# A change to a kernel

A Trainium2 kernel in raw Bass for eight cores. Each change is traced through the code before it is run; then its result is given, and at the end why.

## The inputs

From the reference program:

~~~python
kernel_name = 'mk_decoder_postln_d1_seqx_r8_474e57'
~~~

The reference program's inputs, by name, type and shape, before any split over the cores:

~~~text
x: float32 [8, 128, 512]
ctx_4096: float32 [8, 128, 512]
L0_attn_Wq: float32 [512, 512]
L0_attn_Wk: float32 [512, 128]
L0_attn_Wv: float32 [512, 128]
L0_attn_Wo: float32 [512, 512]
L0_xattn_Wq: float32 [512, 4096]
L0_xattn_Wk: float32 [512, 512]
L0_xattn_Wv: float32 [512, 512]
L0_xattn_Wo: float32 [4096, 512]
L0_ffn_gate_w: float32 [8, 512]
L0_ffn_base_w: float32 [512, 512]
L0_ffn_base_b: float32 [512]
L0_ffn_lora_A: float32 [8, 16, 512]
L0_ffn_lora_B: float32 [8, 512, 16]
~~~

## The kernel

This version passes the check below. Parts that the changes do not touch are left out, as marked.

~~~python
from contextlib import ExitStack
import numpy as np
import concourse.bass as bass
from concourse import mybir
F32 = mybir.dt.float32
F32R = mybir.dt.float32r
BF16 = mybir.dt.bfloat16
U32 = mybir.dt.uint32
ALU = mybir.AluOpType
ACT = mybir.ActivationFunctionType
AX_X = mybir.AxisListType.X
NCORES = 8
P = 128
B, T, D = 8, 128, 512
C = D // P
H, KV, HD = 32, 8, 16
GS = H // KV
HALF = HD // 2
KD = KV * HD
SLOT = 4 * HD
PAIRS = H // 2
NS = KV
QUAD = 2 * HD
XH, XG, XD = 32, 4, 128
HB = 4
QBLOCKS = XH // HB
BLOCK_G = XH // XG // HB
NU = XH // 2
XSCALE = float(XD) ** -0.5
KEYS = 2 * T
E, R, TOPK = 8, 16, 2
ER = E * R
SCALING = 2.0
EPS = 1e-5
MASKED = -1e30
C_COS, C_SIN, C_NSIN, C_IOTA = 0, HD, HD + HALF, HD + 2 * HALF
C_N = C_IOTA + E
XK, XV = 0, 1
def q_block(b):
    return 2 + b if b < 2 else 2 * b + 1
def o_block(b):
    return 4 + 2 * b if b < QBLOCKS - 1 else 2 + 2 * QBLOCKS - 1
BASE = 2 + 2 * QBLOCKS
LORA = BASE + 1
NW = LORA + 1
AG = ER + E
RAWS, SPLITS = 4, 6
EARLY = 4
def decoder(nc, x, xt_in, context, sa_wq, sa_wkv, sa_wo, stream, lora, base_b, table, out):
    with ExitStack() as ctx:
        def sbuf(name, shape, dt=F32, scope=ctx):
            return scope.enter_context(nc.sbuf_tensor(name, shape, dt))
        def sem(name):
            return ctx.enter_context(nc.semaphore(name))
        bank = [ctx.enter_context(nc.psum_tensor(f"bank{i}", [P, 512], F32)) for i in range(8)]
# ... lines 56 to 65 left out
        stats = sbuf("stats", [P, 2, 6])
        meanvar = sbuf("meanvar", [P, 3, 2])
        rms = sbuf("rms", [P, 3, 3])
        squares = sbuf("squares", [P, 3])
        shift = sbuf("shift", [P, 1])
        eps = sbuf("eps", [P, 1])
        unread = sbuf("unread", [P, 5])
        raw = [sbuf(f"raw{i}", [P, C, D]) for i in range(RAWS)]
        wh = [sbuf(f"wh{i}", [P, C, D], F32R) for i in range(EARLY)]
        wl = [sbuf(f"wl{i}", [P, C, D], F32R) for i in range(EARLY)]
        cx_raw = sbuf("cx_raw", [P, C, T])
        cxh = sbuf("cxh", [P, C, T], F32R)
        cxl = sbuf("cxl", [P, C, T], F32R)
# ... lines 79 to 89 left out
        qpad = sbuf("qpad", [P, H, SLOT], F32R, sa)
        kpad = sbuf("kpad", [P, KV, 2, SLOT], F32R, sa)
        qt = sbuf("qt", [P, PAIRS, T], F32R, sa)
# ... lines 93 to 123 left out
        share = sbuf("share", [P, 4], F32, xa)
        gates = sbuf("gates", [P, TOPK + 1, E], F32, xa)
        xa.close()
        made, consts_in, x_in, wo_in, cx_in = (
            sem(n) for n in ("made", "consts_in", "x_in", "wo_in", "cx_in"))
        wkv_in = [sem(f"wkv_in{half}") for half in range(2)]
        wq_in = [sem(f"wq_in{part}") for part in range(3)]
        raw_in = [sem(f"raw_in{s}") for s in range(RAWS)]
        first_keys_in = sem("first_keys_in")
        bias_in, stored = sem("bias_in"), sem("stored")
        w_hi, w_hi_dve, w_split = sem("w_hi"), sem("w_hi_dve"), sem("w_split")
        xt_landed, kv_ready, q_ready = sem("xt_landed"), sem("kv_ready"), sem("q_ready")
        kt_zeroed = sem("kt_zeroed")
        roped_k, roped_q, v_copied = sem("roped_k"), sem("roped_q"), sem("v_copied")
        kt_ready, kt_copied, qt_ready, qt_copied = (sem(n) for n in ("kt_ready", "kt_copied", "qt_ready", "qt_copied"))
        s_ready, max_set, exp_done = (sem(n) for n in ("s_ready", "max_set", "exp_done"))
        pt_ready, pt_copied, sum_ready, at_ready = (sem(n) for n in ("pt_ready", "pt_copied", "sum_ready", "at_ready"))
        at_copied, proj_ready = sem("at_copied"), sem("proj_ready")
        cx_hi, cx_split = sem("cx_hi"), sem("cx_split")
        x1_ready, x1t_ready, x1_hi, x1_split = (sem(n) for n in ("x1_ready", "x1t_ready", "x1_hi", "x1_split"))
        k_done, k_copied, kx_ready, k_hi, k_split = (sem(n) for n in ("k_done", "k_copied", "kx_ready", "k_hi", "k_split"))
# ... lines 145 to 152 left out
        base_skip = sem("base_skip")
        ag_ready, top_set, top_exp, wlow_set = (sem(n) for n in ("ag_ready", "top_set", "top_exp", "wlow_set"))
        lw_ready, lw_copied, ff_ready, out_set = (sem(n) for n in ("lw_ready", "lw_copied", "ff_ready", "out_set"))
        var_ready, sd_ready, ff_done, left_set = (sem(n) for n in ("var_ready", "sd_ready", "ff_done", "left_set"))
        dve_chain = sem("dve_chain")
        block = ctx.enter_context(nc.Block())
        QB, KVB, QTB, KTB = (bank[0], bank[2]), bank[1], (bank[3], bank[7]), (bank[5], bank[6])
        SC, SUM, AT, WO_ACC = bank[0:3], bank[5], bank[6], bank[7]
        KB, VB, KXB, X1B = (bank[4], bank[0]), bank[1], bank[2], bank[3:5]
        XS, XPT, XO, XQT, XQ, XY = bank[0:2], bank[2:4], bank[4], bank[5], bank[6], bank[7]
        WARM_START, WARM_NORM = 10, 6
        X2B, FFB, AGB, LWB, IDLE = bank[0:2], bank[2:4], bank[4], bank[5], bank[6]
        def PT(w):
            return bank[3] if w == 0 or w % 2 else bank[4]
        def chunked(ap):
            return ap[:, :].rearrange("p (c n) -> p c n", c=C)
        def flat(ap):
            return ap.rearrange("p a b -> p (a b)")
        def raw_count(n):
            return 16 * (n // RAWS + 1)
        HALVES = [slice(a * (D // 2), (a + 1) * (D // 2)) for a in range(2)]
        def piece(tile, n, j):
            return tile[n % len(tile)][:, j, :]
        def base_rows(c):
            return raw[BASE % RAWS][:, c, :]
        def lora_rows():
            return flat(raw[LORA % RAWS][:])[:, 0:D]
        def gate_rows(c):
            return flat(raw[LORA % RAWS][:])[:, D + c * AG:D + (c + 1) * AG]
        PIECES = [(n, j) for n in range(BASE) for j in range(C)]
        DVE_PIECES = [(XK, C - 2), (XK, C - 1)] + [(n, j) for n in (XV, q_block(0)) for j in range(C)]
        ACT_PIECES = [piece for piece in PIECES if piece not in DVE_PIECES]
        def piece_no(n, j):
            return n * C + j + 1
        def HIGH_SET(n, j):
            if (n, j) in DVE_PIECES:
                return w_hi_dve, DVE_PIECES.index((n, j)) + 1
            return w_hi, ACT_PIECES.index((n, j)) + 1
        @block.sync
        def _(sp):
            sp.dma_start(xt[:], xt_in).then_inc(xt_landed, 16)
            for half in range(2):
                chunks = slice(half * C // 2, (half + 1) * C // 2)
                sp.dma_start(wkv[:, chunks, :], sa_wkv[:, chunks, :]).then_inc(wkv_in[half], 16)
            sp.dma_start(consts[:], table).then_inc(consts_in, 16)
            for half in range(2):
                chunks = slice(half * C // 2, (half + 1) * C // 2)
                sp.dma_start(wq[:, 0, chunks, :], sa_wq[0, :, chunks, :]).then_inc(wq_in[half], 16)
            sp.dma_start(wq[:, 1], sa_wq[1]).then_inc(wq_in[2], 16)
            sp.dma_start(cx_raw[:], context).then_inc(cx_in, 16)
            sp.dma_start(xin[:], x).then_inc(x_in, 16)
            for n in range(NW):
                if n >= RAWS:
                    sp.wait_ge(w_split, C * (n - RAWS + 1))
                if n == LORA:
                    sp.dma_start(flat(raw[n % RAWS][:])[:, 0:D + C * AG], lora).then_inc(raw_in[n % RAWS], 16)
                elif n == XK:
                    sp.dma_start(raw[n][:, 0:C // 2, :], stream[n][:, 0:C // 2, :]).then_inc(first_keys_in, 16)
                    sp.dma_start(raw[n][:, C // 2:, :], stream[n][:, C // 2:, :]).then_inc(raw_in[n], 16)
                else:
                    sp.dma_start(raw[n % RAWS][:], stream[n]).then_inc(raw_in[n % RAWS], 16)
                if n == XV:
                    sp.dma_start(wo[:], sa_wo).then_inc(wo_in, 16)
                if n == BASE:
                    sp.wait_ge(proj_ready, 1)
                    sp.dma_start(bias[:], base_b).then_inc(bias_in, 16)
            sp.wait_ge(left_set, 1)
            sp.dma_start(out[:, HALVES[0]], y[:, HALVES[0]]).then_inc(stored, 16)
            sp.wait_ge(stored, 32)
        @block.gpsimd
        def _(pool):
            pool.memset(ident[:], 0.0).then_inc(made, 1)
            pool.memset(maskb[:], 0.0).then_inc(made, 1)
            pool.wait_ge(made, 2)
            pool.affine_select(out=ident[:], in_=ident[:], compare_op=ALU.not_equal, fill=1.0, base=0,
                               pattern=[[-1, P]], channel_multiplier=1).then_inc(made, 1)
            pool.affine_select(out=maskb[:], in_=maskb[:], compare_op=ALU.is_ge, fill=MASKED, base=0,
                               pattern=[[-1, P]], channel_multiplier=1).then_inc(made, 1)
            pool.wait_ge(made, 4)
            pool.tensor_copy(identb[:], ident[:]).then_inc(made, 1)
            pool.memset(kpad[:, :, :, 3 * HD:].bitcast(F32), 0.0).then_inc(made, 1)
            pool.memset(qpad[:, :, 3 * HD:].bitcast(F32), 0.0).then_inc(made, 1)
            for side in (0, 2):
                pool.memset(vpad[:, :, side * HD:(side + 1) * HD], 0.0).then_inc(made, 1)
            for part in range(3):
                pool.memset(onepad[:, part * HD:(part + 1) * HD], float(part == 1)).then_inc(made, 1)
            pool.memset(ones[:], 1.0).then_inc(made, 1)
            pool.memset(eps[:], EPS).then_inc(made, 1)
            pool.wait_ge(cx_hi, 1)
            pool.tensor_tensor(cxl[:], cx_raw[:], cxh[:].bitcast(F32), ALU.subtract).then_inc(cx_split, 1)
            for n, j in PIECES:
                pool.wait_ge(*HIGH_SET(n, j))
                pool.tensor_tensor(piece(wl, n, j), piece(raw, n, j), piece(wh, n, j).bitcast(F32),
                                   ALU.subtract).then_inc(w_split, 1)
            pool.wait_ge(raw_in[BASE % RAWS], raw_count(BASE))
            for c in range(C):
                skip = base_rows(c)[:, c * P:(c + 1) * P]
                pool.tensor_tensor(skip, skip, ident[:], ALU.add).then_inc(base_skip, 1)
        @block.tensor
        def _(pe):
            def transpose_blocks(dst, srcs):
                for j, s in enumerate(srcs):
                    last = pe.transpose(dst[:, j * P:(j + 1) * P], s, ident[:])
                return last
            def passes(lh, ll, rh, rl):
                return [(ll, rh), (lh, rl), (lh, rh)]
            def run(o, ops, first=True, last=True):
                for i, (l, r) in enumerate(ops):
                    mm = pe.matmul(o, l, r, start=(first and i == 0), stop=(last and i == len(ops) - 1),
                                   skip_group_check=True)
                return mm
            def times_block(sh, sl, n, chunks=range(C)):
                ops = []
                for c in chunks:
                    ops += passes(sh[:, c, :], sl[:, c, :], wh[n % SPLITS][:, c, :], wl[n % SPLITS][:, c, :])
                return ops
            def warm_up(n, unread_bank=bank[4]):
                column, row = (nc.const_aps.tensor(1.0, [P, width], BF16) for width in (1, 512))
                for _ in range(n):
                    pe.matmul(unread_bank[0:1, :], column, row, start=True, stop=True)
            def project_kv():
                pe.wait_ge(xt_landed, 16)
                for c in range(C):
                    if c % (C // 2) == 0:
                        pe.wait_ge(wkv_in[c // (C // 2)], 16)
                    mm = pe.matmul(KVB[:, 0:2 * KD], xt[:, c, :], wkv[:, c, :], start=(c == 0), stop=(c == C - 1))
                mm.then_inc(kv_ready, 1)
            def project_q(a):
                if a == 1:
                    pe.wait_ge(wq_in[2], 16)
                for c in range(C):
                    if a == 0 and c % (C // 2) == 0:
                        pe.wait_ge(wq_in[c // (C // 2)], 16)
                    mm = pe.matmul(QB[a][:, 0:D // 2], xt[:, c, :], wq[:, a, c, :],
                                   start=(c == 0), stop=(c == C - 1))
                mm.then_inc(q_ready, 1)
            def add_x():
                pe.wait_ge(x_in, 16)
                pe.wait_ge(qt_copied, 4)
                pe.matmul(WO_ACC[:], ident[:], xin[:], start=True, stop=False, skip_group_check=True)
            def transpose_k(half):
                if half == 0:
                    pe.wait_ge(roped_k, 1)
                transpose_blocks(KTB[half], [flat(kpad[:, g]).bitcast(F32) for g in range(4 * half, 4 * half + 4)])\
                    .then_inc(kt_ready, 1)
            def transpose_q(part):
                pe.wait_ge(roped_q, part // 2 + 1)
                if part >= 2:
                    pe.wait_ge(qt_copied, part - 1)
                transpose_blocks(QTB[part % 2], [flat(qpad[:, 2 * j:2 * j + 2, :]).bitcast(F32)
                                                 for j in range(4 * part, 4 * part + 4)]).then_inc(qt_ready, 1)
            def scores(w):
                if w % 2 == 0:
                    pe.wait_ge(qt_copied, w // 2 + 1)
                if w % 4 == 0:
                    pe.wait_ge(kt_copied, 2 * (w // 4 + 1))
                if w == 1:
                    pe.wait_ge(v_copied, 1)
                if w == 2:
                    pe.wait_ge(roped_q, 2)
                if w >= 3:
                    pe.wait_ge(exp_done, w - 2)
                pe.matmul(SC[w % 3][:], identb[:], maskb[:].unsqueeze(1).to_broadcast([P, GS, T]),
                          start=True, stop=False, skip_group_check=True)
                for j in range(2):
                    mm = pe.matmul(SC[w % 3][:, 2 * j * T:2 * (j + 1) * T], qt[:, 2 * w + j, :], flat(kt[:, w]),
                                   start=False, stop=(j == 1), skip_group_check=True)
                mm.then_inc(s_ready, 1)
            def transpose_probs(w):
                pe.wait_ge(exp_done, w + 1)
                if w == 0:
                    pe.wait_ge(qt_copied, 3)
                elif w == 2:
                    pe.wait_ge(k_copied, 1)
                else:
                    pe.wait_ge(pt_copied, max(w - 1, 1))
                transpose_blocks(PT(w), [probs[:, w % 2, j, :] for j in range(GS)]).then_inc(pt_ready, 1)
            def by_quadrant(o, c, stationary):
                for e in range(2):
                    for quad in range(4):
                        w, i = 2 * c + quad // 2, 2 * (quad % 2) + e
                        mm = pe.matmul(o[quad * QUAD:(quad + 1) * QUAD, 0:T], stationary(w, (1 - e) * HD),
                                       pt[:, w % 4, i, :], start=(e == 0), stop=(e == 1), skip_group_check=True)
                return mm
            def weigh_values(c):
                pe.wait_ge(pt_copied, 2 * c + 2)
                if c == 0:
                    pe.wait_ge(kt_copied, 4)
                    pe.wait_ge(made, 12)
                else:
                    pe.wait_ge(at_copied, c)
                by_quadrant(SUM, c, lambda w, o: onepad[:, o:o + QUAD]).then_inc(sum_ready, 1)
                by_quadrant(AT, c, lambda w, o: vpad[:, w, o:o + QUAD]).then_inc(at_ready, 1)
            def project_out(c):
                pe.wait_ge(at_copied, c + 1)
                if c == 0:
                    pe.wait_ge(wo_in, 16)
                mm = pe.matmul(WO_ACC[:], attn_t[:, c, :], wo[:, c, :], start=False, stop=(c == C - 1),
                               skip_group_check=True)
                if c == C - 1:
                    mm.then_inc(proj_ready, 1)
            def project_keys(src, chunks=range(C)):
                for c in chunks:
                    if src == 0:
                        pe.wait_ge(cx_split, 1)
                        pe.wait_ge(w_split, piece_no(XK, c))
                    else:
                        pe.wait_ge(x1_split, 2)
                    mm = run(KB[src][:], times_block(*((cxh, cxl), (xth, xtl))[src], XK, (c,)), c == 0, c == C - 1)
                    if c == C - 1:
                        mm.then_inc(k_done, 1)
            def project_values(src, chunks=range(C)):
                for c in chunks:
                    if src == 0:
                        pe.wait_ge(exp_done, NS)
                        pe.wait_ge(w_split, piece_no(XV, c))
                    elif c == 0:
                        pe.wait_ge(v_split, 1)
                    mm = run(VB[:], times_block(*((cxh, cxl), (xth, xtl))[src], XV, (c,)), c == 0, c == C - 1)
                    if c == C - 1:
                        mm.then_inc(v_done, 1)
            def transpose_keys(src):
                pe.wait_ge(k_copied, src + 1)
                if src == 1:
                    pe.wait_ge(k_split, 1)
                transpose_blocks(KXB, [kraw[:, g * XD:(g + 1) * XD] for g in range(XG)]).then_inc(kx_ready, 1)
            def transpose_x1():
                for a in range(2):
                    pe.wait_ge(x1_ready, a + 1)
                    transpose_blocks(X1B[a], [x1[:, c * P:(c + 1) * P] for c in (2 * a, 2 * a + 1)]).then_inc(x1t_ready, 1)
            def project_queries(b, halves=(0, 1)):
                n = q_block(b)
                for half in halves:
                    pe.wait_ge(w_split, piece_no(n, 2 * half + 1))
                    if half == 0:
                        if b == 0:
                            pe.wait_ge(x1_split, 2)
                            pe.wait_ge(at_copied, C)
                        else:
                            pe.wait_ge(xq_copied, b)
                    mm = run(XQ[:], times_block(xth, xtl, n, range(2 * half, 2 * half + 2)), half == 0, half == 1)
                    if half == 1:
                        mm.then_inc(xq_done, 1)
            def transpose_queries(b):
                pe.wait_ge(xq_copied, b + 1)
                if b >= 1:
                    pe.wait_ge(xq_split, b)
                transpose_blocks(XQT, [qraw[:, j * XD:(j + 1) * XD] for j in range(HB)]).then_inc(xqt_ready, 1)
            def cross_scores(u):
# ... lines 402 to 410 left out
                for j in range(2):
                    h = 2 * (u % 2) + j
                    mm = run(XS[u % 2][:, j * KEYS:(j + 1) * KEYS],
                             passes(xqh[:, b % 2, h, :], xql[:, b % 2, h, :], kh[:, g, :], kl[:, g, :]))
                mm.then_inc(xs_done, 1)
            def cross_transpose(u):
                pe.wait_ge(xp_normed, u + 1)
                if u >= 2:
                    pe.wait_ge(xpt_split, u - 1)
                transpose_blocks(XPT[u % 2], [xp[:, u % 2, j, s * T:(s + 1) * T] for s in range(2) for j in range(2)])\
                    .then_inc(xpt_ready, 1)
            def cross_values(u):
                g = u // 2 // BLOCK_G
                pe.wait_ge(xpt_split, u + 1)
                if u >= 1:
                    pe.wait_ge(xo_split, u)
                ops = []
                for s in range(2):
                    ops += passes(vh[:, s, g, :], vl[:, s, g, :], xpth[:, u % 2, s, :], xptl[:, u % 2, s, :])
                run(XO[:, 0:2 * T], ops).then_inc(xo_ready, 1)
            def cross_out(u):
                n = o_block(u // 2)
                pe.wait_ge(xo_split, u + 1)
                if u % 2 == 0:
                    pe.wait_ge(w_split, piece_no(n, C - 1))
                ops = []
                for j in range(2):
                    cols, h = slice(j * T, (j + 1) * T), 2 * (u % 2) + j
                    ops += passes(xoh[:, u % 2, cols], xol[:, u % 2, cols],
                                  wh[n % SPLITS][:, h, :], wl[n % SPLITS][:, h, :])
                run(XY[:], ops, u == 0, u == NU - 1).then_inc(xout_done, 1)
            warm_up(WARM_START)
            project_kv()
            project_q(0)
            pe.wait_ge(made, 7)
            transpose_k(0)
            transpose_k(1)
            project_q(1)
            transpose_q(0)
            transpose_q(1)
            scores(0)
            scores(1)
            transpose_q(2)
            transpose_q(3)
            scores(2)
            project_keys(0, (0, 1))
            transpose_probs(0)
            scores(3)
            project_keys(0, (2, 3))
            transpose_probs(1)
            scores(4)
            add_x()
            for w in range(2, NS):
                transpose_probs(w)
                if w + 3 < NS:
                    scores(w + 3)
                if w % 2 == 0:
                    weigh_values(w // 2 - 1)
                elif w >= 5:
                    project_out(w // 2 - 2)
            weigh_values(C - 1)
            project_out(2)
            project_out(3)
            project_values(0, range(C - 1))
            transpose_keys(0)
            transpose_x1()
            project_values(0, (C - 1,))
            project_keys(1)
            project_queries(0)
            transpose_keys(1)
            project_values(1, (0,))
            transpose_queries(0)
            project_values(1, (1, 2, 3))
# ... lines 484 to 531 left out
        def _(act):
            pieces = iter(ACT_PIECES)
            def copy(o, i, scale=1.0):
                return act.activation(o, i, ACT.Copy, scale=scale)
            def weights_high(count):
                for _ in range(count):
                    n, j = next(pieces, (None, None))
                    if n is None:
                        return
                    if j == 0:
                        if n == XK:
                            act.wait_ge(first_keys_in, 16)
                        else:
                            act.wait_ge(raw_in[n % RAWS], raw_count(n))
                        if n == EARLY:
                            act.wait_ge(proj_ready, 1)
                        if n >= SPLITS:
                            act.wait_ge(*LAST_USE(n - SPLITS))
                    copy(piece(wh, n, j), piece(raw, n, j)).then_inc(w_hi, 1)
            def LAST_USE(n):
                if n == XK:
                    return k_done, 2
                if n == XV:
                    return v_done, 2
                for b in range(QBLOCKS):
                    if n == q_block(b):
                        return xq_done, b + 1
                    if n == o_block(b):
                        return xout_done, 2 * b + 2
            def exponentials(g):
                act.wait_ge(max_set, g + 1)
                if g >= 2:
                    act.wait_ge(pt_ready, g - 1)
                for i in range(GS):
                    last = act.activation(probs[:, g % 2, i, :], SC[g % 3][:, i * T:(i + 1) * T], ACT.Exp,
                                          bias=smax[:, g % 3, i:i + 1])
                last.then_inc(exp_done, 1)
            def keys_in_blocks(half):
                act.wait_ge(kt_ready, half + 1)
                for u in range(2):
                    rows = slice(u * SLOT, (u + 1) * SLOT)
                    copy(kt[rows, 4 * half:4 * half + 4, u, :],
                         KTB[half][rows, :].rearrange("p (g t) -> p g t", g=4)).then_inc(kt_copied, 1)
            def queries_scaled(part):
                act.wait_ge(qt_ready, part + 1)
                copy(qt[:, 4 * part:4 * part + 4, :], chunked(QTB[part % 2]), HD ** -0.5).then_inc(qt_copied, 1)
            def probs_copy(g):
                act.wait_ge(pt_ready, g + 1)
                if g >= 4:
                    act.wait_ge(at_ready, g // 2 - 1)
                copy(pt[:, g % 4], chunked(PT(g))).then_inc(pt_copied, 1)
            def keys_copy(src):
                act.wait_ge(k_done, src + 1)
                if src == 1:
                    act.wait_ge(kx_ready, 1)
                copy(kraw[:], KB[src][:]).then_inc(k_copied, 1)
            def keys_high(src):
                act.wait_ge(kx_ready, src + 1)
                copy(kh[:, :, src * T:(src + 1) * T], chunked(KXB)).then_inc(k_hi, 1)
            def values_high(src):
                act.wait_ge(v_done, src + 1)
                copy(vh[:, src], chunked(VB)).then_inc(v_hi, 1)
            def queries_copy(b):
                act.wait_ge(xq_done, b + 1)
                if b >= 1:
                    act.wait_ge(xqt_ready, b)
                copy(qraw[:], XQ[:], XSCALE).then_inc(xq_copied, 1)
            def queries_high(b):
                act.wait_ge(xqt_ready, b + 1)
                if b >= 2:
                    act.wait_ge(xs_done, 2 * (b - 1))
                copy(xqh[:, b % 2], chunked(XQT)).then_inc(xq_hi, 1)
            def cross_exp(u):
                act.wait_ge(xmax_set, u + 1)
                for j in range(2):
                    s = XS[u % 2][:, j * KEYS:(j + 1) * KEYS]
                    last = act.activation(s, s, ACT.Exp, bias=xmax[:, u % 2, j:j + 1],
                                          accum_out=xsum[:, u % 2, 0, j:j + 1])
                last.then_inc(xexp_done, 1)
            def cross_pt_high(u):
                act.wait_ge(xpt_ready, u + 1)
                if u >= 2:
                    act.wait_ge(xo_ready, u - 1)
                copy(xpth[:, u % 2], XPT[u % 2][:, :].rearrange("p (s n) -> p s n", s=2)).then_inc(xpt_hi, 1)
            brought = iter(range(5))
            def bring_table(function):
                i = next(brought)
                act.activation(unread[:, i:i + 1], eps[:], function)
            def deviation(k):
                act.wait_ge(var_ready, k + 1)
                act.activation(rms[:, k, 0:1], meanvar[:, k, 1:2], ACT.Sqrt, bias=eps[:]).then_inc(sd_ready, 1)
            def rows_high(banks, ready, done):
                for a in range(2):
                    act.wait_ge(ready, a + 1)
                    copy(xth[:, 2 * a:2 * a + 2, :], banks[a][:, 0:2 * T].rearrange("p (c n) -> p c n", c=2)).then_inc(done, 1)
            act.wait_ge(kt_zeroed, 2)
            keys_in_blocks(0)
            act.wait_ge(roped_k, 1)
            copy(vpad[:, :, HD:2 * HD], KVB[:, KD:2 * KD].rearrange("p (g d) -> p g d", g=KV)).then_inc(v_copied, 1)
            act.wait_ge(cx_in, 16)
            copy(cxh[:], cx_raw[:]).then_inc(cx_hi, 1)
            queries_scaled(0)
            queries_scaled(1)
            weights_high(2)
            exponentials(0)
            queries_scaled(2)
            queries_scaled(3)
            exponentials(1)
            keys_in_blocks(1)
            act.wait_ge(made, 14)
            for w in range(NS):
                probs_copy(w)
                if w + 2 < NS:
                    exponentials(w + 2)
                if w == 0:
                    keys_copy(0)
                if w == NS - 2:
                    bring_table(ACT.Sqrt)
            weights_high(2)
            weights_high(2)
            deviation(0)
            weights_high(2)
            rows_high(X1B, x1t_ready, x1_hi)
            bring_table(ACT.Exp)
            weights_high(2)
            values_high(0)
# ... lines 658 to 686 left out
            act.wait_ge(x2t_ready, 2)
            copy(x2t[:, 2:4, :], X2B[1][:, 0:2 * T].rearrange("p (c n) -> p c n", c=2)).then_inc(x2t_copied[1], 1)
            act.wait_ge(top_set, 1)
            act.activation(share[:, 1:2], share[:, 0:1], ACT.Exp).then_inc(top_exp, 1)
            bring_table(ACT.Sqrt)
            act.wait_ge(lw_ready, 1)
            copy(lw[:], LWB[:, 0:T]).then_inc(lw_copied, 1)
            deviation(2)
            act.wait_ge(ff_done, 1)
# ... lines 696 to 700 left out
        def _(dve):
            chain = [0]
            def link(ins):
                chain[0] += 1
                ins.then_inc(dve_chain, 1)
                dve.wait_ge(dve_chain, chain[0])
            def low(o, whole, high):
                return dve.tensor_tensor(o, whole, high.bitcast(F32), ALU.subtract)
            def rotate(src, heads, part):
                v = src.rearrange("p (h d) -> p h d", h=heads)
                r1, r2 = rot1[:, part, 0:heads, :], rot2[:, part, 0:heads, :]
                cos = consts[:, C_COS:C_COS + HD].unsqueeze(1).to_broadcast([P, heads, HD])
                nsin = consts[:, C_NSIN:C_NSIN + HALF].unsqueeze(1).to_broadcast([P, heads, HALF])
                sin = consts[:, C_SIN:C_SIN + HALF].unsqueeze(1).to_broadcast([P, heads, HALF])
                dve.tensor_tensor(r1, v, cos, ALU.mult)
                dve.tensor_tensor(r2[:, :, 0:HALF], v[:, :, HALF:], nsin, ALU.mult)
                link(dve.tensor_tensor(r2[:, :, HALF:], v[:, :, 0:HALF], sin, ALU.mult))
                link(dve.tensor_tensor(r1, r1, r2, ALU.add))
                return r1
            def rope_k():
                whole = rotate(KVB[:, 0:KD], KV, 2)
                for u in range(2):
                    last = dve.tensor_copy(kpad[:, :, u, 0:2 * HD].rearrange("p g (two d) -> p g two d", two=2),
                                           whole.unsqueeze(2).to_broadcast([P, KV, 2, HD]))
                link(last)
                low(kpad[:, :, :, 2 * HD:3 * HD], whole.unsqueeze(2).to_broadcast([P, KV, 2, HD]), kpad[:, :, :, 0:HD])\
                    .then_inc(roped_k, 1)
            def rope_q(a):
                whole = rotate(QB[a][:, 0:D // 2], H // 2, a)
                o = qpad[:, a * H // 2:(a + 1) * H // 2, :].rearrange("p h (four d) -> p h four d", four=4)
                link(dve.tensor_copy(o[:, :, 0:3:2, :], whole.unsqueeze(2).to_broadcast([P, H // 2, 2, HD])))
                low(o[:, :, 1, :], whole, o[:, :, 0, :]).then_inc(roped_q, 1)
            dve_pieces = iter(DVE_PIECES)
            def weight_high():
                n, j = next(dve_pieces)
                if j == 0 or n == XK:
                    dve.wait_ge(raw_in[n % RAWS], raw_count(n))
                dve.tensor_copy(piece(wh, n, j), piece(raw, n, j)).then_inc(w_hi_dve, 1)
            def negated_maximum(g):
                dve.wait_ge(s_ready, g + 1)
                if g >= 3:
                    dve.wait_ge(exp_done, g - 2)
                dve.tensor_reduce(smax[:, g % 3, :], chunked(SC[g % 3]), AX_X, ALU.max, negate=True).then_inc(max_set, 1)
            def attn_normalized(c):
                dve.wait_ge(sum_ready, c + 1)
                link(dve.reciprocal(share_of[:, c % 2, :], SUM[:, 0:T]))
                dve.wait_ge(at_ready, c + 1)
                dve.tensor_tensor(attn_t[:, c, :], AT[:, 0:T], share_of[:, c % 2, :], ALU.mult).then_inc(at_copied, 1)
# ... lines 749 to 763 left out
            def normalized(k, o, src):
                return dve.tensor_scalar(o, src, meanvar[:, k, 0:1], rms[:, k, 1:2], ALU.subtract, ALU.mult)
            def layer_norm(k, src, done):
                statistics(k, (src[:],))
                for a in range(2):
                    normalized(k, x1[:, HALVES[a]], src[:, HALVES[a]]).then_inc(done, 1)
            def rows_low(banks, high, done):
                for a in range(2):
                    dve.wait_ge(high, a + 1)
                    s = slice(2 * a, 2 * a + 2)
                    low(xtl[:, s, :], banks[a][:, 0:2 * T].rearrange("p (c n) -> p c n", c=2), xth[:, s, :]).then_inc(done, 1)
            def keys_low(src):
                dve.wait_ge(k_hi, src + 1)
                s = slice(src * T, (src + 1) * T)
                low(kl[:, :, s], chunked(KXB), kh[:, :, s]).then_inc(k_split, 1)
            def values_low(src):
                dve.wait_ge(v_hi, src + 1)
                low(vl[:, src], chunked(VB), vh[:, src]).then_inc(v_split, 1)
            def queries_low(b):
                dve.wait_ge(xq_hi, b + 1)
                low(xql[:, b % 2], chunked(XQT), xqh[:, b % 2]).then_inc(xq_split, 1)
            def cross_max(u):
                dve.wait_ge(xs_done, u + 1)
                if u >= 2:
                    dve.wait_ge(xexp_done, u - 1)
                dve.tensor_reduce(xmax[:, u % 2, :], XS[u % 2][:, :].rearrange("p (j k) -> p j k", j=2), AX_X, ALU.max,
                                  negate=True).then_inc(xmax_set, 1)
            def cross_norm(u):
                dve.wait_ge(xexp_done, u + 1)
                if u >= 2:
                    dve.wait_ge(xpt_ready, u - 1)
                link(dve.reciprocal(xsum[:, u % 2, 1, :], xsum[:, u % 2, 0, :]))
                for j in range(2):
                    last = dve.tensor_scalar(xp[:, u % 2, j, :], XS[u % 2][:, j * KEYS:(j + 1) * KEYS],
                                             xsum[:, u % 2, 1, j:j + 1], None, ALU.mult)
                last.then_inc(xp_normed, 1)
            def cross_pt_low(u):
                dve.wait_ge(xpt_hi, u + 1)
                low(xptl[:, u % 2], XPT[u % 2][:, :].rearrange("p (s n) -> p s n", s=2), xpth[:, u % 2]).then_inc(xpt_split, 1)
            def split_out(u):
                dve.wait_ge(xo_ready, u + 1)
                if u >= 2:
                    dve.wait_ge(xout_done, u - 1)
                link(dve.tensor_copy(xoh[:, u % 2], XO[:, 0:2 * T]))
                low(xol[:, u % 2], XO[:, 0:2 * T], xoh[:, u % 2]).then_inc(xo_split, 1)
            for u in range(2):
                dve.memset(kt[u * SLOT:(u + 1) * SLOT, :, 1 - u, :].bitcast(F32), 0.0).then_inc(kt_zeroed, 1)
            dve.wait_ge(consts_in, 16)
            dve.wait_ge(kv_ready, 1)
            rope_k()
            for a in range(2):
                dve.wait_ge(q_ready, a + 1)
                rope_q(a)
            negated_maximum(0)
            negated_maximum(1)
            weight_high()
            weight_high()
            for w in range(2, NS):
                negated_maximum(w)
                weight_high()
                if w % 2 == 0 and w >= 4:
                    attn_normalized(w // 2 - 2)
            weight_high()
            weight_high()
            attn_normalized(2)
            attn_normalized(3)
            dve.wait_ge(proj_ready, 1)
            layer_norm(0, WO_ACC, x1_ready)
            rows_low(X1B, x1_hi, x1_split)
            values_low(0)
            keys_low(0)
            keys_low(1)
# ... lines 836 to 858 left out
            link(dve.max(top[:], AGB[:, ER:AG]))
            dve.tensor_tensor(share[:, 0:1], top[:, 1:2], top[:, 0:1], ALU.subtract).then_inc(top_set, 1)
            link(dve.max_index(topi[:], top[:], AGB[:, ER:AG]))
            link(dve.tensor_copy(topf[:], topi[:, 0:TOPK]))
# ... lines 863 to 877 left out
def _rows_by_chunk(w):
    return np.ascontiguousarray(w.reshape(-1, P, w.shape[1]).transpose(1, 0, 2))
def _stream(wq, wk, wv, wo, base_w):
    blocks = {XK: _rows_by_chunk(wk), XV: _rows_by_chunk(wv), BASE: _rows_by_chunk(base_w.T)}
    for b in range(QBLOCKS):
        blocks[q_block(b)] = _rows_by_chunk(wq[:, b * HB * XD:(b + 1) * HB * XD])
        blocks[o_block(b)] = _rows_by_chunk(wo[b * HB * XD:(b + 1) * HB * XD, :])
    return np.stack([blocks[n] for n in range(LORA)])
def _table():
    inv = (1.0 / np.float32(500000.0) ** (np.arange(0, HD, 2, dtype=np.float32) / np.float32(HD))).astype(np.float32)
    angle = np.arange(T, dtype=np.float32)[:, None] * inv[None, :]
    cos, sin = np.cos(angle), np.sin(angle)
    iota = np.broadcast_to(np.arange(E, dtype=np.float32), (T, E))
    return np.ascontiguousarray(np.concatenate([cos, cos, sin, -sin, iota], axis=1).astype(np.float32))
def kernel(x, ctx_4096, L0_attn_Wq, L0_attn_Wk, L0_attn_Wv, L0_attn_Wo, L0_xattn_Wq, L0_xattn_Wk, L0_xattn_Wv,
# ... lines 893 to 895 left out
    x, context, wq, wk, wv, wo, xwq, xwk, xwv, xwo, gate, base, base_b, lora_a, lora_b = (np.asarray(a) for a in (
        x, ctx_4096, L0_attn_Wq, L0_attn_Wk, L0_attn_Wv, L0_attn_Wo, L0_xattn_Wq, L0_xattn_Wk, L0_xattn_Wv,
        L0_xattn_Wo, L0_ffn_gate_w, L0_ffn_base_w, L0_ffn_base_b, L0_ffn_lora_A, L0_ffn_lora_B))
# ... lines 899 to 912 left out
    args = [nc.dram_tensor(f"in_{n}", maps[0][n].shape, F32, kind="ExternalInput").ap()
            for n in ("x", "xt", "context", "wq", "wkv", "wo", "stream", "lora", "base_b", "table")]
    o = nc.dram_tensor("out", (T, D), F32, kind="ExternalOutput").ap()
# ... lines 916 to 919 left out
~~~

## The check

Each version is built for the chip and then run in the instruction-level simulator with its race detector on. The run must end, and the outputs must be finite and agree with the reference within bounds. A version can fail by a data race, a semaphore race, a deadlock, NaN or inf, wrong values, a read of memory that it has not written, or a refusal by the build. The simulator fills memory that was never written with NaN and refuses most reads of bytes that still belong to an earlier tile. The race detector takes semaphore waits and drains, with what follows from them, as order. Queue order serves between TensorE's matmuls and transposes, except in the row-tile case below; on another engine it does not order a compute instruction's write after an earlier compute instruction's read, whatever the distance. It also counts as data races, when nothing orders them, two engines on one PSUM bank and 32-partition quadrant, reads included; two matmuls from different row tiles of one tiling mode into one bank and quadrant; and two Pool instructions in which different Q7 cores both read or both write the same 16 partitions, the cores being counted from each operand's start partition. A wait on an engine's compute instruction covers its earlier compute instructions. Most reads of SBUF or PSUM bytes last written under another tensor's name are refused, padding included.

## Change 1, to the kernel above

~~~diff
--- before.py
+++ after.py
@@ -69,7 +69,7 @@
         squares = sbuf("squares", [P, 3])
         shift = sbuf("shift", [P, 1])
         eps = sbuf("eps", [P, 1])
-        unread = sbuf("unread", [P, 5])
+        unread = sbuf("unread", [P, 6])
         raw = [sbuf(f"raw{i}", [P, C, D]) for i in range(RAWS)]
         wh = [sbuf(f"wh{i}", [P, C, D], F32R) for i in range(EARLY)]
         wl = [sbuf(f"wl{i}", [P, C, D], F32R) for i in range(EARLY)]
@@ -127,7 +127,7 @@
         made, consts_in, x_in, wo_in, cx_in = (
             sem(n) for n in ("made", "consts_in", "x_in", "wo_in", "cx_in"))
         wkv_in = [sem(f"wkv_in{half}") for half in range(2)]
-        wq_in = [sem(f"wq_in{part}") for part in range(3)]
+        wq_in = [sem(f"wq_in{part}") for part in range(4)]
         raw_in = [sem(f"raw_in{s}") for s in range(RAWS)]
         first_keys_in = sem("first_keys_in")
         bias_in, stored = sem("bias_in"), sem("stored")
@@ -156,7 +156,7 @@
         var_ready, sd_ready, ff_done, left_set = (sem(n) for n in ("var_ready", "sd_ready", "ff_done", "left_set"))
         dve_chain = sem("dve_chain")
         block = ctx.enter_context(nc.Block())
-        QB, KVB, QTB, KTB = (bank[0], bank[2]), bank[1], (bank[3], bank[7]), (bank[5], bank[6])
+        QB, KVB, QTB, KTB = (bank[0], bank[4]), bank[1], (bank[3], bank[7], bank[7], bank[5]), (bank[5], bank[6])
         SC, SUM, AT, WO_ACC = bank[0:3], bank[5], bank[6], bank[7]
         KB, VB, KXB, X1B = (bank[4], bank[0]), bank[1], bank[2], bank[3:5]
         XS, XPT, XO, XQT, XQ, XY = bank[0:2], bank[2:4], bank[4], bank[5], bank[6], bank[7]
@@ -180,7 +180,7 @@
         def gate_rows(c):
             return flat(raw[LORA % RAWS][:])[:, D + c * AG:D + (c + 1) * AG]
         PIECES = [(n, j) for n in range(BASE) for j in range(C)]
-        DVE_PIECES = [(XK, C - 2), (XK, C - 1)] + [(n, j) for n in (XV, q_block(0)) for j in range(C)]
+        DVE_PIECES = [(XK, C - 2), (XK, C - 1)] + [(XV, j) for j in range(C)]
         ACT_PIECES = [piece for piece in PIECES if piece not in DVE_PIECES]
         def piece_no(n, j):
             return n * C + j + 1
@@ -195,10 +195,10 @@
                 chunks = slice(half * C // 2, (half + 1) * C // 2)
                 sp.dma_start(wkv[:, chunks, :], sa_wkv[:, chunks, :]).then_inc(wkv_in[half], 16)
             sp.dma_start(consts[:], table).then_inc(consts_in, 16)
-            for half in range(2):
-                chunks = slice(half * C // 2, (half + 1) * C // 2)
-                sp.dma_start(wq[:, 0, chunks, :], sa_wq[0, :, chunks, :]).then_inc(wq_in[half], 16)
-            sp.dma_start(wq[:, 1], sa_wq[1]).then_inc(wq_in[2], 16)
+            for a in range(2):
+                for half in range(2):
+                    chunks = slice(half * C // 2, (half + 1) * C // 2)
+                    sp.dma_start(wq[:, a, chunks, :], sa_wq[a, :, chunks, :]).then_inc(wq_in[2 * a + half], 16)
             sp.dma_start(cx_raw[:], context).then_inc(cx_in, 16)
             sp.dma_start(xin[:], x).then_inc(x_in, 16)
             for n in range(NW):
@@ -238,8 +238,6 @@
                 pool.memset(onepad[:, part * HD:(part + 1) * HD], float(part == 1)).then_inc(made, 1)
             pool.memset(ones[:], 1.0).then_inc(made, 1)
             pool.memset(eps[:], EPS).then_inc(made, 1)
-            pool.wait_ge(cx_hi, 1)
-            pool.tensor_tensor(cxl[:], cx_raw[:], cxh[:].bitcast(F32), ALU.subtract).then_inc(cx_split, 1)
             for n, j in PIECES:
                 pool.wait_ge(*HIGH_SET(n, j))
                 pool.tensor_tensor(piece(wl, n, j), piece(raw, n, j), piece(wh, n, j).bitcast(F32),
@@ -277,18 +275,16 @@
                         pe.wait_ge(wkv_in[c // (C // 2)], 16)
                     mm = pe.matmul(KVB[:, 0:2 * KD], xt[:, c, :], wkv[:, c, :], start=(c == 0), stop=(c == C - 1))
                 mm.then_inc(kv_ready, 1)
-            def project_q(a):
-                if a == 1:
-                    pe.wait_ge(wq_in[2], 16)
-                for c in range(C):
-                    if a == 0 and c % (C // 2) == 0:
-                        pe.wait_ge(wq_in[c // (C // 2)], 16)
+            def project_q(a, half):
+                pe.wait_ge(wq_in[2 * a + half], 16)
+                for c in range(half * C // 2, (half + 1) * C // 2):
                     mm = pe.matmul(QB[a][:, 0:D // 2], xt[:, c, :], wq[:, a, c, :],
-                                   start=(c == 0), stop=(c == C - 1))
-                mm.then_inc(q_ready, 1)
+                                   start=(c == 0), stop=(c == C - 1), skip_group_check=True)
+                if half == 1:
+                    mm.then_inc(q_ready, 1)
             def add_x():
                 pe.wait_ge(x_in, 16)
-                pe.wait_ge(qt_copied, 4)
+                pe.wait_ge(qt_copied, 3)
                 pe.matmul(WO_ACC[:], ident[:], xin[:], start=True, stop=False, skip_group_check=True)
             def transpose_k(half):
                 if half == 0:
@@ -297,10 +293,12 @@
                     .then_inc(kt_ready, 1)
             def transpose_q(part):
                 pe.wait_ge(roped_q, part // 2 + 1)
-                if part >= 2:
-                    pe.wait_ge(qt_copied, part - 1)
-                transpose_blocks(QTB[part % 2], [flat(qpad[:, 2 * j:2 * j + 2, :]).bitcast(F32)
-                                                 for j in range(4 * part, 4 * part + 4)]).then_inc(qt_ready, 1)
+                if part == 2:
+                    pe.wait_ge(qt_copied, 2)
+                if part == 3:
+                    pe.wait_ge(kt_copied, 2)
+                transpose_blocks(QTB[part], [flat(qpad[:, 2 * j:2 * j + 2, :]).bitcast(F32)
+                                             for j in range(4 * part, 4 * part + 4)]).then_inc(qt_ready, 1)
             def scores(w):
                 if w % 2 == 0:
                     pe.wait_ge(qt_copied, w // 2 + 1)
@@ -308,8 +306,6 @@
                     pe.wait_ge(kt_copied, 2 * (w // 4 + 1))
                 if w == 1:
                     pe.wait_ge(v_copied, 1)
-                if w == 2:
-                    pe.wait_ge(roped_q, 2)
                 if w >= 3:
                     pe.wait_ge(exp_done, w - 2)
                 pe.matmul(SC[w % 3][:], identb[:], maskb[:].unsqueeze(1).to_broadcast([P, GS, T]),
@@ -321,9 +317,9 @@
             def transpose_probs(w):
                 pe.wait_ge(exp_done, w + 1)
                 if w == 0:
-                    pe.wait_ge(qt_copied, 3)
+                    pe.wait_ge(qt_copied, 1)
                 elif w == 2:
-                    pe.wait_ge(k_copied, 1)
+                    pe.wait_ge(roped_q, 2)
                 else:
                     pe.wait_ge(pt_copied, max(w - 1, 1))
                 transpose_blocks(PT(w), [probs[:, w % 2, j, :] for j in range(GS)]).then_inc(pt_ready, 1)
@@ -337,6 +333,7 @@
             def weigh_values(c):
                 pe.wait_ge(pt_copied, 2 * c + 2)
                 if c == 0:
+                    pe.wait_ge(qt_copied, 4)
                     pe.wait_ge(kt_copied, 4)
                     pe.wait_ge(made, 12)
                 else:
@@ -354,6 +351,8 @@
             def project_keys(src, chunks=range(C)):
                 for c in chunks:
                     if src == 0:
+                        if c == 0:
+                            pe.wait_ge(pt_copied, NS - 1)
                         pe.wait_ge(cx_split, 1)
                         pe.wait_ge(w_split, piece_no(XK, c))
                     else:
@@ -441,40 +440,48 @@
                 run(XY[:], ops, u == 0, u == NU - 1).then_inc(xout_done, 1)
             warm_up(WARM_START)
             project_kv()
-            project_q(0)
+            project_q(0, 0)
+            project_q(0, 1)
             pe.wait_ge(made, 7)
             transpose_k(0)
             transpose_k(1)
-            project_q(1)
+            project_q(1, 0)
             transpose_q(0)
+            project_q(1, 1)
+            scores(0)
             transpose_q(1)
-            scores(0)
             scores(1)
+            scores(2)
+            transpose_probs(0)
+            scores(3)
+            transpose_probs(1)
             transpose_q(2)
             transpose_q(3)
-            scores(2)
-            project_keys(0, (0, 1))
-            transpose_probs(0)
-            scores(3)
-            project_keys(0, (2, 3))
-            transpose_probs(1)
             scores(4)
             add_x()
-            for w in range(2, NS):
-                transpose_probs(w)
-                if w + 3 < NS:
-                    scores(w + 3)
-                if w % 2 == 0:
-                    weigh_values(w // 2 - 1)
-                elif w >= 5:
-                    project_out(w // 2 - 2)
-            weigh_values(C - 1)
+            transpose_probs(2)
+            scores(5)
+            weigh_values(0)
+            transpose_probs(3)
+            scores(6)
+            transpose_probs(4)
+            scores(7)
+            weigh_values(1)
+            transpose_probs(5)
+            project_out(0)
+            transpose_probs(6)
+            weigh_values(2)
+            project_out(1)
+            transpose_probs(7)
+            project_keys(0, (0, 1))
+            weigh_values(3)
             project_out(2)
+            project_keys(0, (2, 3))
             project_out(3)
             project_values(0, range(C - 1))
             transpose_keys(0)
+            project_values(0, (C - 1,))
             transpose_x1()
-            project_values(0, (C - 1,))
             project_keys(1)
             project_queries(0)
             transpose_keys(1)
@@ -613,7 +620,7 @@
                 if u >= 2:
                     act.wait_ge(xo_ready, u - 1)
                 copy(xpth[:, u % 2], XPT[u % 2][:, :].rearrange("p (s n) -> p s n", s=2)).then_inc(xpt_hi, 1)
-            brought = iter(range(5))
+            brought = iter(range(6))
             def bring_table(function):
                 i = next(brought)
                 act.activation(unread[:, i:i + 1], eps[:], function)
@@ -624,31 +631,39 @@
                 for a in range(2):
                     act.wait_ge(ready, a + 1)
                     copy(xth[:, 2 * a:2 * a + 2, :], banks[a][:, 0:2 * T].rearrange("p (c n) -> p c n", c=2)).then_inc(done, 1)
+            act.wait_ge(made, 14)
+            bring_table(ACT.Exp)
             act.wait_ge(kt_zeroed, 2)
             keys_in_blocks(0)
             act.wait_ge(roped_k, 1)
             copy(vpad[:, :, HD:2 * HD], KVB[:, KD:2 * KD].rearrange("p (g d) -> p g d", g=KV)).then_inc(v_copied, 1)
+            keys_in_blocks(1)
+            queries_scaled(0)
+            queries_scaled(1)
+            exponentials(0)
+            exponentials(1)
+            probs_copy(0)
+            exponentials(2)
+            probs_copy(1)
+            queries_scaled(2)
+            queries_scaled(3)
+            exponentials(3)
             act.wait_ge(cx_in, 16)
             copy(cxh[:], cx_raw[:]).then_inc(cx_hi, 1)
-            queries_scaled(0)
-            queries_scaled(1)
+            probs_copy(2)
+            exponentials(4)
             weights_high(2)
-            exponentials(0)
-            queries_scaled(2)
-            queries_scaled(3)
-            exponentials(1)
-            keys_in_blocks(1)
-            act.wait_ge(made, 14)
-            for w in range(NS):
-                probs_copy(w)
-                if w + 2 < NS:
-                    exponentials(w + 2)
-                if w == 0:
-                    keys_copy(0)
-                if w == NS - 2:
-                    bring_table(ACT.Sqrt)
-            weights_high(2)
-            weights_high(2)
+            probs_copy(3)
+            exponentials(5)
+            probs_copy(4)
+            exponentials(6)
+            probs_copy(5)
+            exponentials(7)
+            probs_copy(6)
+            probs_copy(7)
+            bring_table(ACT.Sqrt)
+            keys_copy(0)
+            weights_high(4)
             deviation(0)
             weights_high(2)
             rows_high(X1B, x1t_ready, x1_hi)
@@ -725,11 +740,16 @@
                 link(last)
                 low(kpad[:, :, :, 2 * HD:3 * HD], whole.unsqueeze(2).to_broadcast([P, KV, 2, HD]), kpad[:, :, :, 0:HD])\
                     .then_inc(roped_k, 1)
-            def rope_q(a):
-                whole = rotate(QB[a][:, 0:D // 2], H // 2, a)
+            def rotate_q(a):
+                dve.wait_ge(q_ready, a + 1)
+                return rotate(QB[a][:, 0:D // 2], H // 2, a)
+            def split_q(a, whole):
                 o = qpad[:, a * H // 2:(a + 1) * H // 2, :].rearrange("p h (four d) -> p h four d", four=4)
                 link(dve.tensor_copy(o[:, :, 0:3:2, :], whole.unsqueeze(2).to_broadcast([P, H // 2, 2, HD])))
                 low(o[:, :, 1, :], whole, o[:, :, 0, :]).then_inc(roped_q, 1)
+            def context_low():
+                dve.wait_ge(cx_hi, 1)
+                low(cxl[:], cx_raw[:], cxh[:]).then_inc(cx_split, 1)
             dve_pieces = iter(DVE_PIECES)
             def weight_high():
                 n, j = next(dve_pieces)
@@ -811,21 +831,27 @@
             dve.wait_ge(consts_in, 16)
             dve.wait_ge(kv_ready, 1)
             rope_k()
-            for a in range(2):
-                dve.wait_ge(q_ready, a + 1)
-                rope_q(a)
+            split_q(0, rotate_q(0))
             negated_maximum(0)
             negated_maximum(1)
+            second_half = rotate_q(1)
+            negated_maximum(2)
+            split_q(1, second_half)
+            negated_maximum(3)
             weight_high()
+            negated_maximum(4)
             weight_high()
-            for w in range(2, NS):
-                negated_maximum(w)
-                weight_high()
-                if w % 2 == 0 and w >= 4:
-                    attn_normalized(w // 2 - 2)
+            context_low()
+            negated_maximum(5)
             weight_high()
+            negated_maximum(6)
+            attn_normalized(0)
+            negated_maximum(7)
+            weight_high()
+            attn_normalized(1)
             weight_high()
             attn_normalized(2)
+            weight_high()
             attn_normalized(3)
             dve.wait_ge(proj_ready, 1)
             layer_norm(0, WO_ACC, x1_ready)
~~~

### Trace

1. The diff, hunk by hunk.
 - `unread` goes from 5 to 6 columns, and `wq_in` from 3 to 4 semaphores.
 - `QB[1]` moves from bank 2 to bank 4; `QTB` becomes banks 3, 7, 7, 5.
 - `DVE_PIECES` drops the four pieces of `q_block(0)`, leaving 6; `ACT_PIECES` gains four.
 - SP loads `wq` in four parts.
 - Pool loses the `cxl` subtraction and its `cx_hi` wait.
 - `project_q` is split in halves.
 - Waits change in `add_x`, `transpose_q`, `scores`, `transpose_probs`, `weigh_values`, `project_keys`.
 - The PE main order is rewritten; `project_keys(0)` goes to the end of attention.
 - ACT is reordered, with an early Exp table load.
 - DVE splits `rope_q`, gains `context_low`, and is reordered.

2. Loads and `project_q`. `wq_in[2 * a + half]` gives indices 0 to 3, each receiving one 16 and each waited before chunks 0,1 or 2,3. Start is set at `c == 0` only, stop at `c == 3`. `transpose_q(0)` sits between the halves of `project_q(1)`, but writes bank 3, while `QB[1]` is bank 4. By the Trainium skill's PSUM page, `first_mm` clears only its own bank, so bank 4's partial sum survives.

3. Bank 4 in order: warm-up, `project_q(1)`, DVE's `rotate_q(1)`, `PT(2)`, `PT(4)`, `PT(6)`, `KB[0]`, `X1B[1]`. Can `transpose_probs(2)` overtake the rotate? It waits `roped_q` 2, incremented after linked operations that follow the read. `PT(4)` waits `pt_copied` 3 and `PT(6)` waits 5, so each earlier copy has read the bank. `project_keys(0)` waits `pt_copied` NS - 1 = 7, which covers `probs_copy(6)`. `transpose_x1` follows `transpose_keys(0)`, whose `k_copied` 1 covers the ACT read of `KB[0]`.

4. Banks 3 and 7. Bank 3: `queries_scaled(0)` reads it, and `transpose_probs(0)` waits `qt_copied` 1. `PT(1)`, `PT(3)`, `PT(5)`, `PT(7)` wait `pt_copied` 1, 2, 4, 6; the last bank-3 copy needed is number 1, 2, 4, 6 respectively. `X1B[0]` is behind `weigh_values(3)`, which waits 8. Bank 7: parts 1 and 2 share it; part 2 waits `qt_copied` 2, and `add_x` waits 3, covering `queries_scaled(2)`. Part 3 no longer uses bank 7, so 3 suffices.

5. Banks 5 and 6. `transpose_q(3)` writes bank 5 after `kt_copied` 2, the two copies of `keys_in_blocks(0)`. `weigh_values(0)` then waits `qt_copied` 4 for `queries_scaled(3)` and `kt_copied` 4 for bank 6. Later trips wait `at_copied` c.

6. Score banks. `scores(0)` into bank 0 follows `transpose_q(0)`'s `roped_q` 1, so DVE has read `QB[0]`. `scores(1)` waits `v_copied`, and `roped_k` was waited earlier. Does `scores(2)` miss its removed `roped_q` wait? Bank 2 now has no earlier user. `scores(3)` waits `exp_done` 1, `scores(7)` waits 5. `qt` data: scores 2 and 3 use pairs 4 to 7 under `qt_copied` 2; scores 4 and 5 use 8 to 11 under 3; scores 6 and 7 use 12 to 15 under 4.

7. Can the three streams lock? ACT reaches `queries_scaled(1)`, needing `transpose_q(1)` after `scores(0)`, which needs `qt_copied` 1: already given. `exponentials(2)` needs `max_set` 3; DVE gets there after `rotate_q(1)`, needing only `q_ready` 2. `queries_scaled(2)` needs `roped_q` 2; DVE's `split_q(1)` follows `negated_maximum(2)`, whose `scores(2)` needs only `qt_copied` 2. `exponentials(3)` needs `max_set` 4, from `scores(3)` after `exp_done` 1. Then ACT does `cxh`, and `negated_maximum(4)` is ahead of `context_low`. No cycle up to here.

8. Later trips. `probs_copy(4)` needs `at_ready` 1, and PE's `weigh_values(0)` precedes `transpose_probs(3)`. `weigh_values(1)` needs `at_copied` 1; DVE runs `attn_normalized(0)` after `negated_maximum(6)`, whose `scores(6)` PE issued earlier with `exp_done` 4. `transpose_probs(7)` comes after `weigh_values(2)` with `at_copied` 2, DVE having only `negated_maximum(7)` and a weight copy ahead. `keys_copy(0)` comes after all eight `probs_copy`, and `project_keys(0)` needs `w_split` 1 to 4: two pieces from ACT after `exponentials(4)`, two from DVE. `weigh_values(3)` needs `at_copied` 3, and DVE's only remaining waits there are met by PE work already issued. These waits are all satisfiable.

9. Buffer reuse. `probs` slot 0 at `exponentials(2)` waits `pt_ready` 1. `pt` slot 0 at `probs_copy(4)` waits `at_ready` 1; slots 2 and 3 at `probs_copy(6)` and `(7)` wait 2. `smax` reuse waits `exp_done` g - 2. `share_of[0]` is rewritten by `attn_normalized(2)` after `sum_ready` 3, and PE reached that only after `at_copied` 2, so the earlier read has ended. `rot1` uses parts 0, 1, 2 apart, so `second_half` stays intact across `negated_maximum(2)`; its last add is linked.

10. `context_low` is an SBUF subtract with an F32R output on DVE, the form `low` already takes for others. All operands span 128 partitions from 0, so the quadrant hazard of the skill's VectorE page does not arise. `cx_hi` covers `cx_raw` through ACT's `cx_in` wait. PE waits `cx_split`, which only DVE now increments.

11. Piece counts. DVE calls `weight_high` after maxima 3, 4, 5, 7 and after `attn_normalized` 1 and 2: six for six pieces. `HIGH_SET` is recomputed from the lists, so Pool waits the right semaphore. Block 2 now comes from ACT: `weights_high(4)` after `keys_copy(0)`, behind `raw_in[2]`, before `project_queries(0)` needs it. Block 3 follows in the next two calls of 2.

12. Is the rest of the stream still supplied? ACT owns 72 - 6 = 66 pieces instead of 62, and the printed calls total 2 + 4 + 2 + 2 = 10 in both versions. The left-out ACT lines must supply 56 instead of 52, four pieces later than before. `weights_high` returns when pieces run out, which allows calls beyond the supply, but the count itself is unseen. This stays an open exposure to deadlock.

13. Early table load: `made` 14 covers `eps`, the last Pool memset. `unread` has six columns for one added call. The SBUF growth is four bytes per partition before padding.

14. No printed line leaves a fault. The riskiest new access is `transpose_probs(2)` writing bank 4 after DVE's read of `QB[1]`, closed by `pe.wait_ge(roped_q, 2)`. The doubt left is the unseen supply of four shifted pieces. The forecast is a pass.

Verdict before the run: it passes the check (chance of passing: 81 in 100).

### Result

The version failed with a data race.

~~~text
PsumBankConflict: PSUM bank conflict (core 0): PE WRITE(bank7) and the earlier Activation READ(bank7) both use PSUM bank 7, partitions 0-31, and nothing orders them: the earlier instruction is Activation instruction #24 and engine PE is only synchronized with Activation instructions through #23.
Prior Instruction I-1303 : ACT Activation wait:S[qt_ready]>=4 out=[dt.float32r@qt_set+1536:[[2048, 128], [1, 512]]] in=[dt.float32@bank7_set:[[512, 128], [1, 512]], 0, 0.25, 0] func=ActivationFunctionType.Copy  update:S[qt_copied]++1
Current Instruction I-376 :  PE Matmult wait:S[qt_copied]>=3 out=[dt.float32@bank7_set:[[512, 128], [1, 512]]] in=[dt.float32@xin_set:[[512, 128], [1, 512]], dt.float32@ident_set:[[128, 128], [1, 128]]] start_tensor_calc=True stop_tensor_calc=False tile_size=(128, 128) tile_position=(0, 0) 
~~~

## Trying a fix

The message sets PE's bank 7 write, `add_x` with `qt_copied` 3, against an Activation read of bank 7 that waits `qt_ready` 4. Its output at `qt` offset 1536 = 12 * 128 names `queries_scaled(3)`, whose increment is the fourth. The change made `QTB` four banks, 3, 7, 7, 5, and `transpose_q` writes `QTB[part]`, but `queries_scaled` still reads `QTB[part % 2]`. Part 3 is thus written to bank 5 and read from bank 7. Part 2 is written to bank 7 and read from bank 3, where `transpose_probs(1)` has put probabilities. Raising `add_x` to 4 would silence the message and leave wrong queries. The reader has to use the writer's index; every other printed use of `QTB` does already.

~~~diff
--- before.py
+++ after.py
@@ -582,5 +582,5 @@
             def queries_scaled(part):
                 act.wait_ge(qt_ready, part + 1)
-                copy(qt[:, 4 * part:4 * part + 4, :], chunked(QTB[part % 2]), HD ** -0.5).then_inc(qt_copied, 1)
+                copy(qt[:, 4 * part:4 * part + 4, :], chunked(QTB[part]), HD ** -0.5).then_inc(qt_copied, 1)
             def probs_copy(g):
                 act.wait_ge(pt_ready, g + 1)
~~~

Part 2 is now read from bank 7 before `qt_copied` 3, which `add_x` awaits, and part 3 from bank 5 before `qt_copied` 4, which `weigh_values(0)` awaits. Both reads get the transposes written for them, and no wait or count changes. The remaining risk is a fault that the race hid: the left-out `weights_high` calls must supply 56 pieces where 52 were needed, or the stream stops. That supply is likely sufficient. Chance of passing: 87 in 100.

The patched version passed the check.

The run confirms the one-line patch by the simulator's check; the patched version was not run on a chip. It cures the fault, since the queries now come from the banks that hold their transposes, and it adds no wait. It gives up no part of the change, and the printed code shows no other place to mend. The run ended, so the left-out lines supply the shifted weight pieces. The other hunks were not tested one by one.

## Why change 1 failed

The deciding rule is the check's: two engines on one PSUM bank and quadrant, reads included, need an order between them. A lowered count is sound only if the last read of the bank is among the increments that it counts, or if something else orders that read before the write. Before the change both sides indexed `part % 2`, and `add_x` waited for all four query copies.

The Trainium skill's PSUM page says that such a collision raises an error and corrupts data. The result on a chip would be wrong too: whatever the timing, the code takes wrong query data.

The trace in hindsight. Step 4 went wrong: "`add_x` waits 3, covering `queries_scaled(2)`. Part 3 no longer uses bank 7, so 3 suffices." It moved the reader along with the writer, though no hunk of change 1 touches `queries_scaled`. Evaluating its index for parts 0 to 3 gives banks 3, 7, 3, 7 against writes to 3, 7, 7, 5.

Other steps rest on the same assumption. Step 4's treatment of bank 3 misses that `queries_scaled(2)` reads it. Step 5 credits `queries_scaled(3)` with a bank-5 read that does not happen. Step 6's "`qt` data" check has the counts right, but does not ask which bank the copies read. Step 14's "No printed line leaves a fault" is false, since the line of `queries_scaled` is printed.

The exposure left open in step 12 is not what the first run met, and the patched version ran to its end with the same weight schedule.

To carry over. When a change alters a tuple of buffers or the index by which one side picks from it, evaluate the index of every unchanged writer and reader for each trip. Only then judge a lowered wait on those accesses.
